# A change to a kernel

A Trainium2 kernel in raw Bass. Each change is traced through the code before it is run; then its result is given, and at the end why.

## The inputs

From the reference program:

~~~python
kernel_name = 'mk_xattn_ffn_d2_seqx_r2_e0c076'
~~~

The reference program's inputs, by name, type and shape:

~~~text
x: float32 [8, 512, 512]
ctx_1024: float32 [8, 77, 512]
mask_BxS2_ik0: int32 [8, 77]
L0_xattn_q_w: float32 [512, 512]
L0_xattn_q_b: float32 [512]
L0_xattn_k_w: float32 [512, 512]
L0_xattn_k_b: float32 [512]
L0_xattn_v_w: float32 [512, 512]
L0_xattn_v_b: float32 [512]
L0_ffn_packed_weight: int32 [65536]
L0_ffn_weight_scale: float32 [1]
L0_ffn_bias: float32 [512]
L1_xattn_Wq: float32 [512, 16, 64]
L1_xattn_bq: float32 [16, 64]
L1_xattn_Wk: float32 [512, 16, 64]
L1_xattn_bk: float32 [16, 64]
L1_xattn_Wv: float32 [512, 16, 64]
L1_xattn_bv: float32 [16, 64]
L1_xattn_Wo: float32 [16, 64, 512]
L1_xattn_bo: float32 [512]
L1_ffn_w_freq_real: float32 [512, 512]
L1_ffn_w_freq_imag: float32 [512, 512]
L1_ffn_bias: float32 [512]
~~~

## The kernel

This version passes the check below. Parts that the changes do not touch are left out, as marked.

~~~python
import numpy as np
import concourse.bass as bass
from concourse import mybir
from contextlib import ExitStack
F32 = mybir.dt.float32
F16 = mybir.dt.float16
BF16 = mybir.dt.bfloat16
I32 = mybir.dt.int32
ALU = mybir.AluOpType
ACT = mybir.ActivationFunctionType
AX = mybir.AxisListType
P = 128
B, S, D = 8, 512, 512
KEYS = 77
ROWS = B * KEYS
NT = S // P
ND = D // P
H0, H1 = 32, 64
D1 = 16 * H1
ND1 = D1 // P
# ... lines 21 to 27 left out
MAGIC = 12582912.0
PS = 256.0
BIG = -1e30
class Count:
    def __init__(self):
        self.base, self.local = 0, 0
# ... lines 34 to 64 stand in the diff
PER_HI = {s: sum(u[0] == s for u in HI_ORDER) for s in STAGES}
class Iteration:
    def __init__(self, i, present):
        self.i, self.present = i, present
        lag = {"W": -1, "X": 0, "Y": 1, "Z": 2}
# ... lines 70 to 75 stand in the diff
            if per.get(s):
                out = out + self.done[s] * per[s]
        return out
    def bank(self, *use):
        k = self.order.index(use)
        return k % 2, self.total(PER) + k
    def hi(self, *use):
        return self.total(PER_HI) + self.hi_order.index(use)
    def unit(self, stage, u):
        k = u + (8 if stage == "Y" and "X" in self.present else 0)
        return self.total({"X": 8, "Y": 8}) + k
# ... lines 87 to 101 left out
def program(nc, x, ctxT, mask, wq0, bq0, wk0, bk0, wv0, bv0, packed, wscale, bf0,
# ... lines 103 to 106 left out
    scr_v1 = nc.dram_tensor("scr_v1", (RC * P, 4, 2 * G * H1), F16, kind="Internal").ap()
    keep = ExitStack()
    with keep:
        def sb(stack, name, shape, dt):
            return stack.enter_context(nc.sbuf_tensor(name, shape, dt))
        k = {}
        k["wq0"] = sb(keep, "wq0_hl", [P, 2, ND, D], F16)
        k["wq1"] = sb(keep, "wq1_hl", [P, 2, ND, D1], F16)
# ... lines 115 to 117 left out
        k["ident"] = sb(keep, "ident", [P, P], F32)
        k["identb"] = sb(keep, "identb", [P, P], BF16)
        k["bq0"] = sb(keep, "bq0_s", [P, ND], F32)
        k["bq1"] = sb(keep, "bq1_s", [P, ND1], F32)
        k["bo"] = sb(keep, "bo_b", [P, D], F32)
        k["bf0"] = sb(keep, "bf0_b", [P, D], F32)
        k["bf1"] = sb(keep, "bf1_b", [P, D], F32)
        k["maskall"] = sb(keep, "maskall", [1, B, KEYS], BF16)
        k["scale"] = sb(keep, "scale", [P, 16], F32)
        k["inv"] = sb(keep, "inv", [P, 16], F32)
        k["factor"] = sb(keep, "factor", [P, 8], F32)
# ... lines 129 to 131 left out
S_CTX, S_WK0, S_WV0, S_WK1A, S_WK1B, S_WV1A, S_WV1B, S_K0, S_V0, S_K1, S_V1, S_WF, S_WQ0, S_WQ1, S_WO, S_M = range(16)
F_E0, F_E1, F_PV0, F_OUT, F_WSC, F_A, F_KV = range(7)
# ... lines 134 to 147 left out
    step(dve.tensor_scalar(k["inv"][:, slot:slot + 1], a, 1.0 / 32.0, None, ALU.mult))
def setup_context(nc, k, ctxT, wk0, bk0, wv0, bv0, wk1, bk1, wv1, bv1, scr_k0, scr_k1, scr_v0, scr_v1):
    here = ExitStack()
    with here:
        def sb(name, shape, dt):
            return here.enter_context(nc.sbuf_tensor(name, shape, dt))
        def sem(name):
            return here.enter_context(nc.semaphore(name))
        stage = sb("a_stage", [P, 2, ND, ROWS], F32)
# ... lines 157 to 172 left out
        W = [(S_CTX, ROWS, ctxT), (S_WK0, D, wk0), (S_WV0, D, wv0), (S_WK1A, D, wk1[:, :, 0:D]), (S_WK1B, D, wk1[:, :, D:D1]),
             (S_WV1A, D, wv1[:, :, 0:D]), (S_WV1B, D, wv1[:, :, D:D1])]
# ... lines 175 to 193 left out
        def _(sp):
            for n, (slot, width, src) in enumerate(W):
                if n >= 2:
                    sp.wait_ge(lo_done, nth[n - 2] + 1)
# ... lines 198 to 248 left out
                step(dve.tensor_tensor(k["factor"][:, F_KV:F_KV + 1], k["inv"][:, S_CTX:S_CTX + 1],
                                       k["inv"][:, slot:slot + 1], ALU.mult))
# ... lines 251 to 350 left out
def setup_weights(nc, k, mask, wq0, bq0, packed, wscale, bf0, wq1, bq1, wo, bo, wf, bf1, dft, eye):
    here = ExitStack()
    with here:
# ... lines 354 to 357 left out
        stage = sb("b_stage", [P, 2, 8 * D], F32)
# ... lines 359 to 368 left out
        bank = here.enter_context(nc.psum_tensor("b_bank", [P, 4, D], F32))
# ... lines 370 to 376 left out
        W = [(S_WF, wf_hl, wf, 2 * ND * D), (S_WQ0, k["wq0"], wq0, ND * D), (S_WQ1, k["wq1"], wq1, ND * D1),
             (S_WO, k["wo"], wo, ND1 * D)]
# ... lines 379 to 405 left out
        def _(dve):
# ... lines 407 to 430 left out
            step(dve.tensor_copy(k["identb"][:, :], k["ident"][:, :]))
# ... lines 432 to 451 left out
            step(dve.tensor_scalar(k["factor"][:, F_A:F_A + 1], k["inv"][:, S_WF:S_WF + 1], 4.0 / D, None, ALU.mult))
            for j in range(ND):
                dve.wait_ge(full, 2 * ND + j + 1)
                dve.tensor_scalar(mf[:, j, :], bank[:, j % 4, :], k["factor"][:, F_A:F_A + 1], None, ALU.mult).then_inc(free, 1)
# ... lines 456 to 462 left out
                    step(dve.tensor_scalar(f, k["inv"][:, a:a + 1], c, None, ALU.mult))
                else:
                    step(dve.tensor_scalar(f, k["inv"][:, a:a + 1], k["inv"][:, b:b + 1], None, ALU.mult))
# ... lines 466 to 473 left out
        def _(act):
            def hi_part(n, slot, src, out):
                act.wait_ge(scale_ready, n + 1)
                act.activation(flat(out, 0), src, ACT.Copy, scale=k["scale"][:, slot:slot + 1]).then_inc(hi_done, 1)
            hi_part(0, S_WF, stage[:, 0, :], wf_hl)
            hi_part(1, S_WQ0, stage[:, 1, 0:ND * D], k["wq0"])
            for j in range(2 * ND):
                act.wait_ge(full, j + 1)
                act.activation(a_hl[:, j // ND, 0, j % ND, :], bank[:, j % 4, :], ACT.Copy, scale=0.25).then_inc(a_hi, 1)
# ... lines 483 to 513 left out
def layers(nc, k, x, scr_k0, scr_k1, scr_v0, scr_v1, out):
    here = ExitStack()
    with here:
        def sb(name, shape, dt):
            return here.enter_context(nc.sbuf_tensor(name, shape, dt))
        def sem(name):
            return here.enter_context(nc.semaphore(name))
        x1 = sb("x1", [P, NT, D], F32)
        x2 = sb("x2", [P, NT, D], F32)
        x2b = sb("x2b", [P, NT, D], F32)
        x3 = sb("x3", [P, NT, D], F32)
        xn = sb("xn", [P, NT, D], F32)
        qi = sb("qi", [P, NT, D], BF16)
        xT = sb("xT", [P, 2, ND, S], F16)
        xT4 = sb("xT4", [P, 2, ND, S], F16)
        qiT = sb("qiT", [P, ND, S], BF16)
        q0T = sb("q0T", [P, 2, ND, S], F16)
        qc = sb("qc", [P, 2, ND1, S], F16)
        prT = sb("prT", [CH, 2, G, 3, S], F16)
        pr = [sb(f"pr{i}", [P, 2, GKP], F32) for i in range(4)]
        kd = sb("kd", [P, 2, ND1, KEYS], F16)
# ... lines 535 to 543 left out
        mean, half = sb("mean", [P, 4, NT], F32), sb("half", [P, 4, NT], F32)
        var, rstd = sb("var", [P, 4, NT], F32), sb("rstd", [P, 4, NT], F32)
        mhalf = sb("mhalf", [P, NT], F32)
        amax, ascale, cscale = sb("amax", [P, NT], F32), sb("ascale", [P, NT], F32), sb("cscale", [P, NT], F32)
        sc = here.enter_context(nc.psum_tensor("scores", [P, 2, 2, D], F32))
        ptb = here.enter_context(nc.psum_tensor("ptb", [P, 2, D], F32))
        wb = here.enter_context(nc.psum_tensor("wb", [P, 2, D], F32))
        dve_step, prep = sem("dve_step"), sem("prep")
        x_loaded, k0_loaded, k1_loaded, v0_loaded, v1_loaded, stored = (sem(n) for n in (
            "x_loaded", "k0_loaded", "k1_loaded", "v0_loaded", "v1_loaded", "stored"))
        k0_ready, k1_ready = sem("k0_ready"), sem("k1_ready")
        bank_full, bank_hi, bank_free = sem("bank_full"), sem("bank_hi"), sem("bank_free")
        scores_full, max_ready, exp_done, sums_ready, probs_ready = (sem(n) for n in (
            "scores_full", "max_ready", "exp_done", "sums_ready", "probs_ready"))
        prT_full, prT_hi, prT_free = sem("prT_full"), sem("prT_hi"), sem("prT_free")
        ln_var = [sem(f"ln_var{i}") for i in range(4)]
        ln_rstd = [sem(f"ln_rstd{i}") for i in range(4)]
        ln_done = [sem(f"ln_done{i}") for i in range(4)]
        x1_biased, x2_biased, x3_biased = sem("x1_biased"), sem("x2_biased"), sem("x3_biased")
        x_v = x.rearrange("b (p t) d -> b p t d", t=NT)
        out_v = out.rearrange("b (p t) d -> b p t d", t=NT)
        PIECES = []
        for hh in range(4):
            r = hh * KEYS
            while r < (hh + 1) * KEYS:
                c = r // CH
                n = min((c + 1) * CH, (hh + 1) * KEYS) - r
# ... lines 571 to 583 stand in the diff
                        sp.dma_start(v0b[r0:r0 + n, c, hh - c, :, :, :].rearrange("p h g d -> p (h g d)"), src).then_inc(v0_loaded, 16)
                    else:
                        src = scr_v1[bass.ds(b * KEYS + k0, n), hh, :]
                        sp.dma_start(v1b[r0:r0 + n, :, :, V1SLOT[hh, c], :].rearrange("p h g d -> p (h g) d"),
                                     src.rearrange("p (q d) -> p q d", d=H1)).then_inc(v1_loaded, 16)
            sp.wait_ge(prep, PREP)
            def body(it, loop):
# ... lines 591 to 606 stand in the diff
            walk(sp, body)
            sp.wait_ge(stored, 16 * B)
        @block.gpsimd
        def _(pool):
# ... lines 611 to 620 left out
            def rstd_of(j, b):
                pool.wait_ge(ln_var[j], b + 1)
                pool.tensor_tensor(rstd[:, j, :], var[:, j, :], mhalf[:, :], ALU.pow).then_inc(ln_rstd[j], 1)
            def normalise(U, n):
                p = pr[n % 4]
                pool.wait_ge(sums_ready, U + 1)
# ... lines 627 to 663 stand in the diff
            act.wait_ge(prep, PREP)
            def hi_part(it, use, o, **kw):
                bank, n = it.bank(*use)
                act.wait_ge(bank_full, n + 1)
                src = wb[:, bank, :]
                if len(o.shape) == 3:
                    src = src.rearrange("p (c n) -> p c n", c=ND)
                act.activation(o, src, **kw).then_inc(bank_hi, 1)
            def transposed(it, stage, t, o):
                hi_part(it, (stage, "t", t), o[:, 0, :, t * P:(t + 1) * P], func=ACT.Copy)
            def exp(it, stage, u):
                U = it.unit(stage, u)
                act.wait_ge(max_ready, U + 1)
                f = F_E0 if stage == "X" else F_E1
                for h in range(8):
                    g, col = h // 4, (h % 4) * KEYS
                    ins = act.activation(pr[u % 4][:, g, col:col + KEYS], sc[:, u % 2, g, col:col + KEYS], ACT.Exp,
                                         bias=bias_e[:, u % 4, h:h + 1], scale=k["factor"][:, f:f + 1],
# ... lines 682 to 688 stand in the diff
                               scale=PS).then_inc(prT_hi, 1)
            def diagonal(layer, it, b):
                kd, kb, n, w = (k0d, k0b, 4, H0) if layer == 0 else (k1d, k1b, 2, H1)
                act.wait_ge(k0_loaded if layer == 0 else k1_loaded, (b + 1) * 16)
                for j in range(n):
                    last = act.activation(kb[j * w:(j + 1) * w, :, :, j, :], kd[j * w:(j + 1) * w, :, :, :], ACT.Copy)
                if layer == 0:
                    act.activation(mrow[:, :, :], k["maskall"][:, bass.ds(b, 1), :].broadcast_to([1, 4, KEYS]), ACT.Copy).then_inc(k0_ready, 1)
                else:
                    last.then_inc(k1_ready, 1)
# ... lines 699 to 734 stand in the diff
            step = Chain(dve, dve_step)
            dve.wait_ge(prep, PREP)
            def ln_stats(j, src, tiles):
                for t in tiles:
                    last = dve.bn_stats(stats[:, j, t, :], src[:, t, :])
                if tiles[-1] == NT - 1:
# ... lines 741 to 749 left out
                    dve.tensor_tensor(var[:, j, :], var[:, j, :], half[:, j, :], ALU.add).then_inc(ln_var[j], 1)
            def ln_apply(j, src, tiles, b, signal=True):
                if tiles[0] == 0:
                    dve.wait_ge(ln_rstd[j], b + 1)
                for t in tiles:
                    ins = dve.tensor_scalar(xn[:, t, :], src[:, t, :], mean[:, j, t:t + 1], rstd[:, j, t:t + 1],
# ... lines 756 to 772 stand in the diff
                src = wb[:, bank, :]
                if len(lo.shape) == 3:
                    src = src.rearrange("p (c n) -> p c n", c=ND)
                if isinstance(bias, float):
                    ins = dve.tensor_tensor(lo, src, hi, ALU.subtract)
                else:
                    ins = dve.scalar_tensor_tensor(out=lo, in0=src, scalar=bias, in1=hi, op0=ALU.add, op1=ALU.subtract)
                ins.then_inc(bank_free, 1)
            def add_to(it, use, o, factor, a):
                bank, n = it.bank(*use)
                dve.wait_ge(bank_full, n + 1)
                dve.scalar_tensor_tensor(out=o, in0=wb[:, bank, :], scalar=factor, in1=a,
                                         op0=ALU.mult, op1=ALU.add).then_inc(bank_free, 1)
            def transposed(it, stage, t, o):
                c = slice(t * P, (t + 1) * P)
                lo_part(it, (stage, "t", t), o[:, 1, :, c], o[:, 0, :, c])
            def four(ap):
                return ap.rearrange("p g (h n) -> p g h n", h=4)
            def maxima(it, stage, u):
                U = it.unit(stage, u)
                dve.wait_ge(scores_full, U + 1)
                s = four(sc[:, u % 2, :, 0:GK])
                m = mx[:, u % 4, :].rearrange("p (g h) -> p g h", g=2)
                step(dve.tensor_reduce(m, s, AX.X, ALU.max))
                f = F_E0 if stage == "X" else F_E1
                dve.tensor_scalar(bias_e[:, u % 4, :], mx[:, u % 4, :], k["factor"][:, f:f + 1], -1.0,
                                  ALU.mult, ALU.mult).then_inc(max_ready, 1)
            def sums(it, stage, u):
                U = it.unit(stage, u)
# ... lines 802 to 808 stand in the diff
                    ins = dve.scalar_tensor_tensor(out=pair[1][:, 3 * g:3 * g + 3], in0=ptb[0:CH, g, 0:3 * P].rearrange("p (c n) -> p c n", c=3),
                                                   scalar=PS, in1=pair[0][:, 3 * g:3 * g + 3], op0=ALU.mult, op1=ALU.subtract)
                ins.then_inc(prT_free, 1)
            f = k["factor"]
            def values0_done(it, t):
                add_to(it, ("X", "pv", t), x1[:, t, :], f[:, F_PV0:F_PV0 + 1], x1[:, t, :])
                dve.wait_ge(bank_free, it.bank("X", "pv", t)[1] + 1)
                ln_stats(1, x1, [t])
            def body(it, loop):
                X, Y, Z, Wb = (it.done[s] for s in "XYZW")
                pres = it.present
# ... lines 820 to 910 stand in the diff
            walk(dve, body)
        @block.tensor
        def _(pe):
            pe.wait_ge(prep, PREP)
            ident, identb = k["ident"], k["identb"]
            def take(it, *use):
                bank, n = it.bank(*use)
# ... lines 918 to 935 stand in the diff
                    ins = products(pe, wb[:, bank, :], lambda h: w[:, h, c, m * P:(m + 1) * P], lambda h: src[:, h, c, :],
# ... lines 937 to 943 stand in the diff
                for gg in range(2):
                    g = 2 * half + gg
                    if stage == "X":
                        o = sc[:, u % 2, gg, 0:GK]
                        pe.matmul(o, ones[:, :], mrow[:, :, :].rearrange("o h n -> o (h n)"), start=True, stop=False)
                        ins = products(pe, o, lambda h: q0T[:, h, g, tok],
                                       lambda h: k0b[:, h, g, :, :].rearrange("p j n -> p (j n)"), False, True)
                    else:
                        for e in range(2):
                            pair = 2 * g + e
# ... lines 954 to 956 left out
            def probs_transpose(it, stage, u):
                U = it.unit(stage, u)
                pe.wait_ge(probs_ready, U + 1)
                if not (isinstance(U, int) and U < 1):
                    pe.wait_ge(prT_free, U)
                for gg in range(2):
                    for c in range(3):
                        ins = pe.transpose(ptb[0:CH, gg, c * P:(c + 1) * P], pr[u % 4][:, gg, c * CH:(c + 1) * CH], ident[:, :])
                ins.then_inc(prT_full, 1)
            def values0(it, t):
                bank = take(it, "X", "pv", t)
                pe.wait_ge(prT_free, it.unit("X", 2 * t + 1) + 1)
                first = True
                for g in range(G):
                    for c in range(3):
                        o = wb[:, bank, g * P + c * H0:g * P + (c + 2) * H0]
                        ins = products(pe, o, lambda h: prT[:, h, g, c, t * P:(t + 1) * P], lambda h: v0b[:, c, :, h, g, :],
                                       first, g == G - 1 and c == 2, skip=True)
                        first = False
# ... lines 976 to 983 stand in the diff
                                   lambda h: prT[:, h, g, c, :], n == 0, n == 1)
# ... lines 985 to 1005 stand in the diff
                ins.then_inc(bank_full, 1)
# ... lines 1007 to 1064 stand in the diff
    c, s = np.cos(a), np.sin(a)
    parts = []
    for m in (c, s, -s):
        hi = m.astype(np.float16)
# ... lines 1069 to 1072 left out
def kernel(**inputs):
# ... lines 1074 to 1112 left out
    for name, v in data.items():
        v = np.ascontiguousarray(v)
        arrays[f"in_{name}"] = v
        args.append(nc.dram_tensor(f"in_{name}", v.shape, mybir.dt.from_np(v.dtype), kind="ExternalInput").ap())
# ... lines 1117 to 1120 left out
~~~

## The check

Each version is built for the chip and then run in the instruction-level simulator with its race detector on. The run must end, and the outputs must be finite and agree with the reference within bounds. A version can fail by a data race, a semaphore race, a deadlock, NaN or inf, wrong values, a read of memory that it has not written, or a refusal by the build. The simulator fills memory that was never written with NaN and refuses most reads of bytes that still belong to an earlier tile.

## Change 1, to the kernel above

~~~diff
--- before.py
+++ after.py
@@ -34,31 +34,17 @@
     def next(self):
         self.local += 1
         return self.base + self.local
-BANK_ORDER = []
-for _s in range(10):
-    if _s < NT:
-        BANK_ORDER.append(("Y", "t", _s))
-    if _s % 2 == 1 and _s < 8:
-        BANK_ORDER.append(("Z", "out", _s // 2))
-    if _s in (4, 6, 8):
-        BANK_ORDER.append(("X", "pv", _s // 2 - 2))
-for _m in range(ND1):
-    BANK_ORDER.append(("Y", "q", _m))
-    if _m == 0:
-        BANK_ORDER.append(("X", "pv", NT - 1))
-    if 3 <= _m < 3 + NT:
-        BANK_ORDER.append(("X", "t", _m - 3))
-for _t in range(NT):
-    BANK_ORDER += [("X", "f", _t), ("Z", "t", _t)]
-F1_STEP = {0: 0, 1: 1, 3: 2, 5: 3}
-T1_STEP = {4: (0, 1), 5: (2, 3)}
-for _s in range(10):
-    if _s in F1_STEP:
-        BANK_ORDER.append(("Z", "f", F1_STEP[_s]))
-    BANK_ORDER += [("W", "t", t) for t in T1_STEP.get(_s, ())]
-    if _s >= 6:
-        BANK_ORDER.append(("W", "q", _s - 6))
-BANK_ORDER += [("Y", "pv", j) for j in range(ND1)]
+A_USES = [[("Y", "t", 0), ("Y", "t", 1)], [("Z", "out", 0)], [("Y", "t", 2), ("Y", "t", 3)], [("Z", "out", 1)],
+          [("X", "pv", 0)], [("Z", "out", 2)], [("X", "pv", 1)], [("Z", "out", 3)],
+          [("X", "pv", 2), ("Y", "q", 0)], [("Y", "q", 1)]]
+M_USES = [("X", "pv", 3), ("Y", "q", 2), ("Z", "t", 0), ("Z", "t", 1), ("Y", "q", 3), ("Z", "t", 2), ("Z", "t", 3), ("Y", "q", 4)]
+B_USES = [[("Y", "q", 5)], [("Y", "q", 6), ("X", "t", 0)], [("Y", "q", 7), ("X", "t", 1)],
+          [("X", "t", 2), ("X", "t", 3), ("Z", "f", 0)], [("X", "f", 0), ("X", "f", 1), ("Z", "f", 1)],
+          [("X", "f", 2), ("X", "f", 3), ("Z", "f", 2)], [("Y", "pv", 0), ("Z", "f", 3)], [("Y", "pv", 1), ("Y", "pv", 2)],
+          [("Y", "pv", 3), ("W", "t", 0), ("W", "t", 1), ("W", "t", 2), ("W", "t", 3)], [("W", "q", 0)]]
+C_USES = [("W", "q", 1), ("Y", "pv", 4), ("W", "q", 2), ("Y", "pv", 5), ("W", "q", 3), ("Y", "pv", 6), ("Y", "pv", 7)]
+BANK_ORDER = sum(A_USES, []) + M_USES + sum(B_USES, []) + C_USES
+AFTER_W = len(BANK_ORDER) - 1 - BANK_ORDER.index(("W", "q", 3))
 HI_ORDER = [u for u in BANK_ORDER if u[:2] in (("Y", "t"), ("Y", "q"), ("Z", "t"), ("W", "t"), ("W", "q"), ("Y", "pv"))]
 STAGES = "XYZW"
 PER = {s: sum(u[0] == s for u in BANK_ORDER) for s in STAGES}
@@ -70,6 +56,8 @@
         self.done = {s: (i - lag[s] if s in present else (0 if isinstance(i, int) and i < lag[s] else B)) for s in STAGES}
         self.order = [u for u in BANK_ORDER if u[0] in present]
         self.hi_order = [u for u in HI_ORDER if u[0] in present]
+    def uses(self, listed):
+        return [u for u in listed if u[0] in self.present]
     def total(self, per):
         out = 0
         for s in STAGES:
@@ -571,13 +559,16 @@
                 PIECES.append((hh, c, r - c * CH, r - hh * KEYS, n))
                 r += n
         V1SLOT = {(0, 0): 0, (1, 0): 1, (1, 1): 3, (2, 1): 4, (2, 2): 6, (3, 2): 7}
+        def unit_place(stage, u):
+            return (u // 2, u % 2) if stage == "X" else (u % NT, u // NT)
         PREP = 7
         block = here.enter_context(nc.Block())
         @block.sync
         def _(sp):
-            def load_kv(layer, b):
+            def load_k(layer, b):
                 scr_k, kl, width = (scr_k0, k0_loaded, 2 * ND * KEYS) if layer == 0 else (scr_k1, k1_loaded, 2 * ND1 * KEYS)
                 sp.dma_start(kd[:, :, :, :].rearrange("p h m n -> p (h m n)")[:, 0:width], scr_k[:, b, :]).then_inc(kl, 16)
+            def load_v(layer, b):
                 for hh, c, r0, k0, n in PIECES:
                     if layer == 0:
                         src = scr_v0[bass.ds(b * KEYS + k0, n), hh, :]
@@ -591,16 +582,22 @@
                 i = it.i
                 if "Y" in it.present:
                     sp.wait_ge(k0_ready, it.done["X"] + 1 if "X" in it.present else B)
+                    load_k(1, it.done["Y"])
                     if not (isinstance(i, int) and i == 1):
                         sp.wait_ge(bank_full, it.bank(*it.order[0])[1])
-                    load_kv(1, it.done["Y"])
+                    load_v(1, it.done["Y"])
                 if "W" in it.present:
+                    if "Y" in it.present:
+                        sp.wait_ge(k1_ready, it.done["Y"] + 1)
+                    elif "X" in it.present:
+                        sp.wait_ge(k0_ready, it.done["X"] + 1)
+                    load_k(0, it.done["W"])
+                    if "X" in it.present:
+                        sp.wait_ge(bank_full, it.bank("X", "pv", NT - 1)[1] + 1)
+                    load_v(0, it.done["W"])
                     if "X" in it.present:
                         sp.wait_ge(bank_free, it.bank("X", "f", NT - 1)[1] + 1)
-                    if "Y" in it.present:
-                        sp.wait_ge(k1_ready, it.done["Y"] + 1)
                     sp.dma_start(x1[:, :, :], x_v[it.done["W"]]).then_inc(x_loaded, 16)
-                    load_kv(0, it.done["W"])
                 if "Z" in it.present:
                     sp.wait_ge(bank_free, it.bank("Z", "f", NT - 1)[1] + 1)
                     sp.dma_start(out_v[it.done["Z"]], x3[:, :, :]).then_inc(stored, 16)
@@ -627,37 +624,36 @@
                 v = p[:, :, 0:GK].rearrange("p g (h n) -> p g h n", h=4)
                 s = sm[:, n % 4, :].rearrange("p (g h u) -> p g h u", g=2, u=1).broadcast_to([P, 2, 4, KEYS])
                 pool.tensor_tensor(v, v, s, ALU.mult).then_inc(probs_ready, 1)
-            def add_bias(o, a, bias, ready, normed, b):
-                for t in range(NT):
-                    if normed is not None:
-                        pool.wait_ge(normed, NT * b + t + 1)
-                    pool.tensor_tensor(o[:, t, :], a[:, t, :], bias[:, :], ALU.add).then_inc(ready, 1)
+            def add_bias(o, a, bias, ready, normed, b, t):
+                if normed is not None:
+                    pool.wait_ge(normed, NT * b + t + 1)
+                pool.tensor_tensor(o[:, t, :], a[:, t, :], bias[:, :], ALU.add).then_inc(ready, 1)
             def body(it, loop):
                 X, Y, Z, Wb = (it.done[s] for s in "XYZW")
-                if "X" in it.present:
+                pres = it.present
+                if "X" in pres:
                     for u in range(8):
                         normalise(it.unit("X", u), u)
-                if "Z" in it.present:
+                if "Z" in pres:
                     rstd_of(3, Z)
-                if "X" in it.present:
-                    rstd_of(1, X)
-                if "Y" in it.present:
-                    if "Z" in it.present:
-                        pool.wait_ge(bank_free, it.bank("Z", "out", NT - 1)[1] + 1)
-                    add_bias(x2b, x2, k["bo"], x2_biased, None, Y)
-                if "X" in it.present:
-                    add_bias(x1, x1, k["bf0"], x1_biased, ln_done[1], X)
-                if "Z" in it.present:
-                    add_bias(x3, x3, k["bf1"], x3_biased, ln_done[3], Z)
-                if "W" in it.present and "Y" not in it.present:
-                    rstd_of(0, Wb)
-                if "Y" in it.present:
-                    for u in range(8):
-                        if u == 1 and "W" in it.present:
-                            rstd_of(0, Wb)
+                for t in range(NT):
+                    if t == 2 and "X" in pres:
+                        rstd_of(1, X)
+                    if "Y" in pres:
+                        if t == 0 and "Z" in pres:
+                            pool.wait_ge(bank_free, it.bank("Z", "out", NT - 1)[1] + 1)
+                        add_bias(x2b, x2, k["bo"], x2_biased, None, Y, t)
+                for u in range(8):
+                    if "Z" in pres and u < NT:
+                        add_bias(x3, x3, k["bf1"], x3_biased, ln_done[3], Z, u)
+                    if u == 6 and "X" in pres:
+                        rstd_of(2, X)
+                    if u == 7 and "W" in pres:
+                        rstd_of(0, Wb)
+                    if "Y" in pres:
                         normalise(it.unit("Y", u), u)
-                if "X" in it.present:
-                    rstd_of(2, X)
+                    if "X" in pres and u < NT:
+                        add_bias(x1, x1, k["bf0"], x1_biased, ln_done[1], X, u)
             walk(pool, body)
         @block.scalar
         def _(act):
@@ -682,7 +678,7 @@
                                          accum_out=sm[:, u % 4, h:h + 1])
                 ins.then_inc(exp_done, 1)
             def prT_high(it, stage, u):
-                U, t, h = it.unit(stage, u), u // 2, u % 2
+                U, (t, h) = it.unit(stage, u), unit_place(stage, u)
                 act.wait_ge(prT_full, U + 1)
                 o = prT[:, 0, 2 * h:2 * h + 2, :, t * P:(t + 1) * P]
                 act.activation(o, ptb[0:CH, :, 0:3 * P].rearrange("p g (c n) -> p g c n", c=3), ACT.Copy,
@@ -699,36 +695,34 @@
             def body(it, loop):
                 X, Y, Z, Wb = (it.done[s] for s in "XYZW")
                 pres = it.present
-                if "Y" in pres:
-                    diagonal(1, it, Y)
+                def high(use):
+                    stage, what, n = use
+                    if what == "t" and stage != "X":
+                        transposed(it, stage, n, xT4 if stage == "Z" else xT)
+                    elif what == "q":
+                        q, bias = (qc, k["bq1"]) if stage == "Y" else (q0T, k["bq0"])
+                        hi_part(it, use, q[:, 0, n, :], func=ACT.Identity, bias=bias[:, n:n + 1])
+                    elif use[:2] == ("Y", "pv"):
+                        hi_part(it, use, qc[:, 0, n, :], func=ACT.Copy)
+                def softmax(stage, listed, s):
+                    if stage in pres and s >= 2:
+                        prT_high(it, stage, s - 2)
+                    if stage in pres and s < 8:
+                        exp(it, stage, s)
+                    for use in it.uses(listed[s]):
+                        high(use)
                 for s in range(10):
-                    if "X" in pres and s < 8:
-                        exp(it, "X", s)
-                    if "Y" in pres and s < NT:
-                        transposed(it, "Y", s, xT)
-                    if "X" in pres and s >= 2:
-                        prT_high(it, "X", s - 2)
-                if "Y" in pres:
-                    for m in range(ND1):
-                        hi_part(it, ("Y", "q", m), qc[:, 0, m, :], func=ACT.Identity, bias=k["bq1"][:, m:m + 1])
-                if "Z" in pres:
-                    for t in range(NT):
-                        transposed(it, "Z", t, xT4)
+                    softmax("X", A_USES, s)
+                    if s == 3 and "Y" in pres:
+                        diagonal(1, it, Y)
+                for use in it.uses(M_USES):
+                    high(use)
                 for s in range(10):
-                    if "Y" in pres and s < 8:
-                        exp(it, "Y", s)
-                    if "W" in pres:
-                        for t in T1_STEP.get(s, ()):
-                            transposed(it, "W", t, xT)
-                        if s >= 6:
-                            hi_part(it, ("W", "q", s - 6), q0T[:, 0, s - 6, :], func=ACT.Identity, bias=k["bq0"][:, s - 6:s - 5])
-                    if "Y" in pres and s >= 2:
-                        prT_high(it, "Y", s - 2)
-                if "W" in pres:
-                    diagonal(0, it, Wb)
-                if "Y" in pres:
-                    for j in range(ND1):
-                        hi_part(it, ("Y", "pv", j), qc[:, 0, j, :], func=ACT.Copy)
+                    softmax("Y", B_USES, s)
+                    if s == 8 and "W" in pres:
+                        diagonal(0, it, Wb)
+                for use in it.uses(C_USES):
+                    high(use)
             walk(act, body)
         @block.vector
         def _(dve):
@@ -756,17 +750,19 @@
                                             ALU.subtract, ALU.mult)
                     if signal:
                         ins.then_inc(ln_done[j], 1)
-                    else:
-                        step(ins)
-            def quantise(t):
-                a, c = amax[:, t:t + 1], cscale[:, t:t + 1]
-                step(dve.tensor_reduce(a, xn[:, t, :], AX.X, ALU.max, apply_absolute_value=True))
-                step(dve.tensor_scalar(a, a, 1e-5, None, ALU.max))
-                step(dve.tensor_scalar(c, a, k["factor"][:, F_WSC:F_WSC + 1], None, ALU.mult))
-                step(dve.reciprocal(ascale[:, t:t + 1], a))
-                step(dve.tensor_scalar(ascale[:, t:t + 1], ascale[:, t:t + 1], 127.0, None, ALU.mult))
-                step(dve.tensor_scalar(xn[:, t, :], xn[:, t, :], ascale[:, t:t + 1], MAGIC, ALU.mult, ALU.add))
-                dve.tensor_scalar(qi[:, t, :], xn[:, t, :], MAGIC, 127.0, ALU.subtract, ALU.min).then_inc(ln_done[1], 1)
+                return ins
+            def quantise(t, b):
+                pair = slice(t, t + 2)
+                step(ln_apply(1, x1, [t, t + 1], b, signal=False))
+                step(dve.tensor_reduce(amax[:, pair], xn[:, pair, :], AX.X, ALU.max, apply_absolute_value=True))
+                step(dve.tensor_scalar(amax[:, pair], amax[:, pair], 1e-5, None, ALU.max))
+                dve.tensor_scalar(cscale[:, pair], amax[:, pair], k["factor"][:, F_WSC:F_WSC + 1], None, ALU.mult)
+                step(dve.reciprocal(ascale[:, pair], amax[:, pair]))
+                step(dve.tensor_scalar(ascale[:, pair], ascale[:, pair], 127.0, None, ALU.mult))
+                for j in (t, t + 1):
+                    ins = dve.tensor_scalar(xn[:, j, :], xn[:, j, :], ascale[:, j:j + 1], MAGIC, ALU.mult, ALU.add)
+                step(ins)
+                dve.tensor_scalar(qi[:, pair, :], xn[:, pair, :], MAGIC, 127.0, ALU.subtract, ALU.min).then_inc(ln_done[1], 2)
             def lo_part(it, use, lo, hi, bias=0.0):
                 bank, n = it.bank(*use)
                 dve.wait_ge(bank_hi, it.hi(*use) + 1)
@@ -802,7 +798,7 @@
                 dve.wait_ge(exp_done, U + 1)
                 dve.reciprocal(sm[:, u % 4, :], sm[:, u % 4, :]).then_inc(sums_ready, 1)
             def prT_low(it, stage, u):
-                U, t, h = it.unit(stage, u), u // 2, u % 2
+                U, (t, h) = it.unit(stage, u), unit_place(stage, u)
                 dve.wait_ge(prT_hi, U + 1)
                 pair = [prT[:, j, 2 * h:2 * h + 2, :, t * P:(t + 1) * P].rearrange("p g c n -> p (g c) n") for j in range(2)]
                 for g in range(2):
@@ -820,91 +816,76 @@
                 if loop:
                     start = step.count.base + step.count.local
                     step.count.base, step.count.local = start + (it.i - loop[0]) * STEPS_PER_ITERATION, 0
+                def low(use):
+                    stage, what, n = use
+                    if use[:2] == ("X", "t"):
+                        bank, before = it.bank(*use)
+                        dve.wait_ge(bank_full, before + 1)
+                        dve.tensor_copy(qiT[:, :, n * P:(n + 1) * P], wb[:, bank, :].bitcast(BF16)[:, 0:D].rearrange(
+                            "p (c n) -> p c n", c=ND)).then_inc(bank_free, 1)
+                    elif what == "t":
+                        transposed(it, stage, n, xT4 if stage == "Z" else xT)
+                    elif what == "q":
+                        q, bias = (qc, k["bq1"]) if stage == "Y" else (q0T, k["bq0"])
+                        lo_part(it, use, q[:, 1, n, :], q[:, 0, n, :], bias[:, n:n + 1])
+                    elif use[:2] == ("X", "pv"):
+                        values0_done(it, n)
+                    elif use[:2] == ("Y", "pv"):
+                        lo_part(it, use, qc[:, 1, n, :], qc[:, 0, n, :])
+                    elif what == "out":
+                        if n == 0 and not (isinstance(Z, int) and Z == 0):
+                            dve.wait_ge(stored, 16 * Z)
+                        dve.wait_ge(x2_biased, NT * Z + n + 1)
+                        add_to(it, use, x3[:, n, :], f[:, F_OUT:F_OUT + 1], x2b[:, n, :])
+                    elif use[:2] == ("X", "f"):
+                        dve.wait_ge(x1_biased, NT * X + n + 1)
+                        if "Y" in pres:
+                            dve.wait_ge(x2_biased, NT * Y + n + 1)
+                        add_to(it, use, x2[:, n, :], cscale[:, n:n + 1], x1[:, n, :])
+                    else:
+                        dve.wait_ge(x3_biased, NT * Z + n + 1)
+                        add_to(it, use, x3[:, n, :], k["inv"][:, S_M:S_M + 1], x3[:, n, :])
+                def softmax(stage, listed, s):
+                    if stage in pres:
+                        if 1 <= s < 9:
+                            sums(it, stage, s - 1)
+                        if s < 8:
+                            maxima(it, stage, s)
+                        if s >= 2:
+                            prT_low(it, stage, s - 2)
+                    for use in it.uses(listed[s]):
+                        low(use)
                 for s in range(10):
-                    if "X" in pres and s < 8:
-                        maxima(it, "X", s)
-                    if "Y" in pres and s < NT:
-                        transposed(it, "Y", s, xT)
-                    if "X" in pres and 1 <= s < 9:
-                        sums(it, "X", s - 1)
-                    if "Z" in pres and s % 2 == 1 and s < 8:
-                        t = s // 2
-                        if t == 0 and not (isinstance(Z, int) and Z == 0):
-                            dve.wait_ge(stored, 16 * Z)
-                        dve.wait_ge(x2_biased, NT * Z + t + 1)
-                        add_to(it, ("Z", "out", t), x3[:, t, :], f[:, F_OUT:F_OUT + 1], x2b[:, t, :])
-                    if "X" in pres:
-                        if s >= 2:
-                            prT_low(it, "X", s - 2)
-                        if s in (4, 6, 8):
-                            values0_done(it, s // 2 - 2)
-                    if "Z" in pres and s >= 8:
-                        if s == 8:
-                            dve.wait_ge(bank_free, it.bank("Z", "out", NT - 1)[1] + 1)
-                        ln_stats(3, x3, [2 * s - 16, 2 * s - 15])
-                for m in range(ND1):
-                    if "Y" in pres:
-                        lo_part(it, ("Y", "q", m), qc[:, 1, m, :], qc[:, 0, m, :], k["bq1"][:, m:m + 1])
-                    if "X" in pres:
-                        if m == 0:
-                            values0_done(it, NT - 1)
-                        if 2 <= m < 2 + NT:
-                            ln_apply(1, x1, [m - 2], X, signal=False)
-                            quantise(m - 2)
-                        if 3 <= m < 3 + NT:
-                            t = m - 3
-                            bank, n = it.bank("X", "t", t)
-                            dve.wait_ge(bank_full, n + 1)
-                            dve.tensor_copy(qiT[:, :, t * P:(t + 1) * P], wb[:, bank, :].bitcast(BF16)[:, 0:D].rearrange(
-                                "p (c n) -> p c n", c=ND)).then_inc(bank_free, 1)
-                    if "Z" in pres and m >= 6:
-                        if m == 6 and "X" in pres:
+                    softmax("X", A_USES, s)
+                    if "Z" in pres and s == 8:
+                        dve.wait_ge(bank_free, it.bank("Z", "out", NT - 1)[1] + 1)
+                        ln_stats(3, x3, list(range(NT)))
+                    if "Z" in pres and s == 9:
+                        ln_apply(3, x3, list(range(NT)), Z)
+                for n, use in enumerate(M_USES):
+                    if use[0] in pres:
+                        low(use)
+                    if "X" in pres and n == 4:
+                        quantise(0, X)
+                for s in range(10):
+                    if "W" in pres and s == 8:
+                        if "X" in pres:
                             dve.wait_ge(ln_done[1], NT * (X + 1))
-                        ln_apply(3, x3, [2 * m - 12, 2 * m - 11], Z)
-                for t in range(NT):
-                    if "X" in pres:
-                        dve.wait_ge(x1_biased, NT * X + t + 1)
-                        if "Y" in pres:
-                            dve.wait_ge(x2_biased, NT * Y + t + 1)
-                        add_to(it, ("X", "f", t), x2[:, t, :], cscale[:, t:t + 1], x1[:, t, :])
-                    if "Z" in pres:
-                        transposed(it, "Z", t, xT4)
-                for s in range(10):
-                    if "Y" in pres and s < 8:
-                        maxima(it, "Y", s)
-                    if "Z" in pres and s in F1_STEP:
-                        t = F1_STEP[s]
-                        dve.wait_ge(x3_biased, NT * Z + t + 1)
-                        add_to(it, ("Z", "f", t), x3[:, t, :], k["inv"][:, S_M:S_M + 1], x3[:, t, :])
-                    if "Y" in pres and 1 <= s < 9:
-                        sums(it, "Y", s - 1)
-                    if "W" in pres:
-                        if s == 1:
-                            dve.wait_ge(x_loaded, 16 * (Wb + 1))
-                        if s in (1, 2):
-                            ln_stats(0, x1, [2 * s - 2, 2 * s - 1])
-                        if s == 3:
-                            if "Z" in pres:
-                                dve.wait_ge(bank_full, it.bank("Z", "t", NT - 1)[1] + 1)
-                            ln_apply(0, x1, list(range(NT)), Wb)
-                        for t in T1_STEP.get(s, ()):
-                            transposed(it, "W", t, xT)
-                        if s >= 6:
-                            lo_part(it, ("W", "q", s - 6), q0T[:, 1, s - 6, :], q0T[:, 0, s - 6, :], k["bq0"][:, s - 6:s - 5])
-                    if "Y" in pres and s >= 2:
-                        prT_low(it, "Y", s - 2)
-                if "X" in pres:
-                    dve.wait_ge(bank_free, it.bank("X", "f", NT - 1)[1] + 1)
-                    if "W" in pres:
-                        dve.wait_ge(bank_full, it.bank("W", "t", NT - 1)[1] + 1)
-                for j in range(ND1):
-                    if "Y" in pres:
-                        lo_part(it, ("Y", "pv", j), qc[:, 1, j, :], qc[:, 0, j, :])
-                    if "X" in pres:
-                        if j < 4:
-                            ln_stats(2, x2, [j])
-                        else:
-                            ln_apply(2, x2, [j - 4], X)
+                        ln_apply(0, x1, list(range(NT)), Wb)
+                    softmax("Y", B_USES, s)
+                    if "X" in pres and s == 0:
+                        quantise(2, X)
+                    if "X" in pres and s == 5:
+                        dve.wait_ge(bank_free, it.bank("X", "f", NT - 1)[1] + 1)
+                        ln_stats(2, x2, list(range(NT)))
+                    if "W" in pres and s == 7:
+                        dve.wait_ge(x_loaded, 16 * (Wb + 1))
+                        ln_stats(0, x1, list(range(NT)))
+                for n, use in enumerate(C_USES):
+                    if use[0] in pres:
+                        low(use)
+                    if "X" in pres and n < NT:
+                        ln_apply(2, x2, [n], X)
                 if loop:
                     assert step.count.local == STEPS_PER_ITERATION, step.count.local
                     step.count.base, step.count.local = start + (loop[1] - loop[0]) * STEPS_PER_ITERATION, 0
@@ -918,18 +899,18 @@
                 if not (isinstance(n, int) and n < 2):
                     pe.wait_ge(bank_free, n - 1)
                 return bank
-            def transpose_tiles(it, stage, j, b, tiles):
-                for t in tiles:
-                    bank = take(it, stage, "t", t)
-                    pe.wait_ge(ln_done[j], NT * b + t + 1)
-                    for c in range(ND):
-                        if stage == "X":
-                            ins = pe.transpose(wb[:, bank, :].bitcast(BF16)[:, c * P:(c + 1) * P], qi[:, t, c * P:(c + 1) * P], identb[:, :])
-                        else:
-                            ins = pe.transpose(wb[:, bank, c * P:(c + 1) * P], xn[:, t, c * P:(c + 1) * P], ident[:, :])
-                    ins.then_inc(bank_full, 1)
-            def project(it, stage, m, w, cols, src, what="q"):
-                bank = take(it, stage, what, m)
+            def transpose_tile(it, stage, t):
+                j = "WXYZ".index(stage)
+                bank = take(it, stage, "t", t)
+                pe.wait_ge(ln_done[j], NT * it.done[stage] + t + 1)
+                for c in range(ND):
+                    if stage == "X":
+                        ins = pe.transpose(wb[:, bank, :].bitcast(BF16)[:, c * P:(c + 1) * P], qi[:, t, c * P:(c + 1) * P], identb[:, :])
+                    else:
+                        ins = pe.transpose(wb[:, bank, c * P:(c + 1) * P], xn[:, t, c * P:(c + 1) * P], ident[:, :])
+                ins.then_inc(bank_full, 1)
+            def project(it, stage, m, w, src):
+                bank = take(it, stage, "q", m)
                 if m == 0:
                     pe.wait_ge(bank_free, it.bank(stage, "t", NT - 1)[1] + 1)
                 for c in range(ND):
@@ -937,7 +918,7 @@
                                    c == 0, c == ND - 1)
                 ins.then_inc(bank_full, 1)
             def scores(it, stage, u):
-                U, t, half = it.unit(stage, u), u // 2, u % 2
+                U, (t, half) = it.unit(stage, u), unit_place(stage, u)
                 if not (isinstance(U, int) and U < 2):
                     pe.wait_ge(exp_done, U - 1)
                 tok = slice(t * P, (t + 1) * P)
@@ -976,8 +957,8 @@
                 ins.then_inc(bank_full, 1)
             def values1(it, pair):
                 bank = take(it, "Y", "pv", pair)
-                if pair == 0:
-                    pe.wait_ge(prT_free, it.unit("Y", 7) + 1)
+                if pair % 4 == 0:
+                    pe.wait_ge(prT_free, it.unit("Y", pair + 3) + 1)
                 g, e = pair // 2, pair % 2
                 for n, (c, slot) in enumerate(((0, 0), (1, 2)) if e == 0 else ((1, 4), (2, 6))):
                     ins = products(pe, wb[:, bank, :], lambda h: v1b[:, h, g, slot:slot + 2, :].rearrange("p s d -> p (s d)"),
@@ -985,21 +966,21 @@
                 ins.then_inc(bank_full, 1)
             def output(it, t):
                 bank = take(it, "Z", "out", t)
+                if t == 0:
+                    pe.wait_ge(bank_free, it.bank(*it.order[0])[1])
                 for j in range(ND1):
                     ins = products(pe, wb[:, bank, :], lambda h: qc[:, h, j, t * P:(t + 1) * P], lambda h: k["wo"][:, h, j, :],
                                    j == 0, j == ND1 - 1)
                 ins.then_inc(bank_full, 1)
             def ffn0(it, t):
                 bank = take(it, "X", "f", t)
-                if t == 0:
-                    pe.wait_ge(bank_free, it.bank("X", "t", NT - 1)[1] + 1)
+                pe.wait_ge(bank_free, it.bank("X", "t", t)[1] + 1)
                 for c in range(ND):
                     ins = pe.matmul(wb[:, bank, :], qiT[:, c, t * P:(t + 1) * P], k["tern"][:, c, :], start=c == 0, stop=c == ND - 1)
                 ins.then_inc(bank_full, 1)
             def ffn1(it, t):
                 bank = take(it, "Z", "f", t)
-                if t == 0:
-                    pe.wait_ge(bank_free, it.bank("Z", "t", NT - 1)[1] + 1)
+                pe.wait_ge(bank_free, it.bank("Z", "t", t)[1] + 1)
                 for c in range(ND):
                     ins = products(pe, wb[:, bank, :], lambda h: xT4[:, h, c, t * P:(t + 1) * P], lambda h: k["m"][:, h, c, :],
                                    c == 0, c == ND - 1)
@@ -1007,58 +988,51 @@
             def body(it, loop):
                 X, Y, Z, Wb = (it.done[s] for s in "XYZW")
                 pres = it.present
+                def fill(use):
+                    stage, what, n = use
+                    if what == "t":
+                        transpose_tile(it, stage, n)
+                    elif what == "q":
+                        project(it, stage, n, *((k["wq1"], xT) if stage == "Y" else (k["wq0"], xT)))
+                    elif what == "out":
+                        output(it, n)
+                    elif what == "pv":
+                        (values0 if stage == "X" else values1)(it, n)
+                    else:
+                        (ffn0 if stage == "X" else ffn1)(it, n)
+                def softmax(stage, listed, s):
+                    if stage in pres:
+                        if s + 1 < 8:
+                            if stage == "Y" and s + 1 == NT:
+                                pe.wait_ge(bank_free, it.bank("Y", "q", ND1 - 1)[1] + 1)
+                            scores(it, stage, s + 1)
+                        if s >= 2:
+                            probs_transpose(it, stage, s - 2)
+                    for use in it.uses(listed[s]):
+                        fill(use)
                 if "X" in pres:
                     pe.wait_ge(k0_ready, X + 1)
-                    pe.wait_ge(v0_loaded, 16 * len(PIECES) * (X + 1))
-                    pe.wait_ge(bank_free, it.bank(*it.order[0])[1])
-                if "Z" in pres and "X" not in pres:
-                    pe.wait_ge(bank_free, it.bank(*it.order[0])[1])
+                    later = 0 if isinstance(it.i, int) and it.i < 2 else AFTER_W
+                    pe.wait_ge(bank_free, it.bank(*it.order[0])[1] - later)
+                    scores(it, "X", 0)
                 for s in range(10):
-                    if "X" in pres and s < 8:
-                        scores(it, "X", s)
-                    if "Y" in pres and s < NT:
-                        transpose_tiles(it, "Y", 2, Y, [s])
-                    if "Z" in pres and s % 2 == 1 and s < 8:
-                        output(it, s // 2)
-                    if "X" in pres:
-                        if s >= 2:
-                            probs_transpose(it, "X", s - 2)
-                        if s in (4, 6, 8):
-                            values0(it, s // 2 - 2)
-                for m in range(ND1):
-                    if "Y" in pres:
-                        project(it, "Y", m, k["wq1"], D1, xT)
-                    if "X" in pres:
-                        if m == 0:
-                            values0(it, NT - 1)
-                        if 3 <= m < 3 + NT:
-                            transpose_tiles(it, "X", 1, X, [m - 3])
-                for t in range(NT):
-                    if "X" in pres:
-                        ffn0(it, t)
-                    if "Z" in pres:
-                        transpose_tiles(it, "Z", 3, Z, [t])
+                    if s == 4 and "X" in pres:
+                        pe.wait_ge(v0_loaded, 16 * len(PIECES) * (X + 1))
+                    softmax("X", A_USES, s)
+                for use in it.uses(M_USES):
+                    fill(use)
                 if "Y" in pres:
                     pe.wait_ge(k1_ready, Y + 1)
-                    pe.wait_ge(v1_loaded, 16 * len(PIECES) * (Y + 1))
+                    pe.wait_ge(bank_free, it.bank("Y", "q", 3)[1] + 1)
+                    scores(it, "Y", 0)
                 for s in range(10):
-                    if "Y" in pres and s < 8:
-                        if s == 0:
-                            pe.wait_ge(bank_free, it.bank("Y", "q", ND1 - 1)[1] + 1)
-                        scores(it, "Y", s)
-                    if "Z" in pres and s in F1_STEP:
-                        ffn1(it, F1_STEP[s])
-                    if "W" in pres:
-                        transpose_tiles(it, "W", 0, Wb, T1_STEP.get(s, ()))
-                        if s >= 6:
-                            project(it, "W", s - 6, k["wq0"], D, xT)
-                    if "Y" in pres and s >= 2:
-                        probs_transpose(it, "Y", s - 2)
-                if "Y" in pres:
-                    for j in range(ND1):
-                        values1(it, j)
+                    if s == 6 and "Y" in pres:
+                        pe.wait_ge(v1_loaded, 16 * len(PIECES) * (Y + 1))
+                    softmax("Y", B_USES, s)
+                for use in it.uses(C_USES):
+                    fill(use)
             walk(pe, body)
-STEPS_PER_ITERATION = 4 * 3 + 2 * 8 + NT * 7
+STEPS_PER_ITERATION = 4 * 3 + 2 * 8 + NT // 2 * 6
 def constants():
     n = np.arange(D)
     a = 2.0 * np.pi * ((n[:, None] * n[None, :]) % D) / D
~~~

### Trace

1. The hunks in order.
- BANK_ORDER is rebuilt from A_USES, M_USES, B_USES and C_USES, AFTER_W is new, and `uses` filters a list by stage.
- `unit_place` is new: Y units walk t first, then half.
- sync: `load_kv` is split and its waits move (kd, v0b, v1b, x1).
- gpsimd: biases are interleaved with normalise, and rstd_of calls move.
- scalar: prT_high now precedes exp; `diagonal` moves to s==3 and s==8.
- vector: `quantise` works on pairs and increments ln_done[1] by 2; `low` dispatches; the LN work moves.
- tensor: `fill` dispatches, scores are issued one step early, and waits are changed in values1, output, ffn0 and ffn1.
- STEPS_PER_ITERATION changes.

2. Are the lists complete, and does bank parity survive? X has pv 4, t 4, f 4 = 12. Y has t 4, q 8, pv 8 = 20. Z has out 4, t 4, f 4 = 12. W has t 4, q 4 = 8. All are even, so `k % 2` starts each iteration at bank 0 after an odd-bank use in every subset of stages. `take` waits for bank_free >= n-1, which frees use n-2, the same bank. PE, ACT and DVE all walk A, M, B, C in that order, so bank_full and bank_free count the same uses, and bank_hi those in HI_ORDER, in the same order.

3. Does the softmax order deadlock? PE issues scores 0, then at s=0 scores 1. At s=4, scores 5 waits exp_done for unit 3, issued by ACT at s=3. probs_transpose 2 needs normalise 2, fed by DVE `sums` 2 at s=3, and prT_free for unit 1, also DVE s=3. ACT at s=4 waits prT_full of unit 2, then exp 4 needs maxima 4, which DVE reaches after sums 3. At s=9 only unit 7's transpose remains. No cycle.

4. With prT_high first, are pr and sm reused safely? exp 4 writes pr[0]; prT_high 2 has already waited for transposes through unit 2, including unit 0, and that transpose waited for the pool. bias_e[0] is rewritten by maxima 4 after sums 3 saw exp 3. Closed by `act.wait_ge(prT_full, U + 1)` and the exp_done wait.

5. Does Y's new unit order match its readers? Units 0..3 are half 0 for tokens 0..3, using g 0,1 and pairs 0..3. scores Y 0 waits for q3 freed; unit 4 is issued at s=3 after the wait for q7, filled at s=2. values1 pair 0 at s=6 waits for unit 3, whose prT_low is DVE s=5; pair 4 waits for unit 7 (DVE s=9) and sits in C. Pairs 0..3 overwrite qc 0..3 only after bank_full of Y pv 0, which PE fills behind scores 7; half 1 reads qc 4..7. The remaining operand lines of scores are left out; the printed `pair = 2 * g + e` agrees.

6. qc is also Z's input. Could Y q0 at A s=8 overwrite it too soon? The last output is at s=7, and ACT writes qc only after bank_full of Y q0. The Trainium skill's tensor page says matmuls start and complete in program order, so the outputs have read. Conversely, `output` at t==0 waits for every bank_free of the earlier iterations, covering Y pv 7.

7. AFTER_W: after W q3 come Y pv 6 and 7, so it is 2. With i >= 2 the previous iteration had Y, and first-2 means W q3 is freed and q0T complete. For i=0 or 1 there is no earlier Y, and `later` is 0. The symbolic iterations take 2; the walk ranges are left out, but the symbolic i must exceed 1 for all four stages to be present.

8. DMA buffers. load_k(1) waits k0_ready X+1, so ACT has read kd. load_k(0) waits k1_ready Y+1, or k0_ready X+1 at i=0. load_v(1) waits bank_full for all previous uses; load_v(0) waits for X pv 3. x1 waits for X f3 freed, which itself follows x1_biased. At i=-1 nothing precedes the loads. `diagonal(0)` overwrites k0b and mrow after ACT's own X exps, which follow all X scores. v0_loaded is awaited before the first pv at s=4, v1_loaded before Y pv 0.

9. xn passes through four norms. ln_apply 3 at A s=9 follows the Y t3 low, so PE has read. quantise(0) comes after M index 4; Z t0,t1 are at 2 and 3 and drained. quantise(2) at B s=0 follows Z t2,t3. ln_apply 0 at B s=8 waits ln_done[1]; ln_apply 2 in C follows the W t lows at s=8. Each tile is drained before rewrite.

10. Pool order. Could rstd_of block a normalise that DVE needs? rstd 3 follows X normalise 7; ln_var[3] is set at DVE s=8, and rstd is read at s=9. rstd 1 needs ln_stats at M index 0 and is read at index 4. rstd 2 at u=6 needs DVE s=5. rstd 0 at u=7 needs x stats at s=7 and precedes ln_apply 0 at s=8; normalise 6, ahead of it, needs sums 6 at s=7. DVE's X f3 at s=5 needs x1_biased at u=3, whose normalise 3 needs sums 3 at s=4. Z f0..3 at s=3,4,5,6 need u=0..3. All flow.

11. x2b: the pool reads x2 with no direct wait, but its prior rstd_of(2) waited for ln_var[2], issued after all x2 writes. It writes x2b after Z out 3 freed the old contents. X f0 rewrites x2 only after x2_biased.

12. quantise steps: ln_apply, reduce, max, reciprocal, multiply, last MAGIC op = 6 per pair, 12 in all, matching `NT // 2 * 6`. cscale carries no step, but the next stepped reciprocal follows it on a strict FIFO and X f reads it far later. The pair's increment of 2 still brings ln_done[1] to 4 per batch; t=0 waits 1 and gets 2, safely late. The skill's overview states compute increments as 1, leaving a small doubt about legality; `then_inc` takes a count as an argument.

13. qiT and xT4: the narrowed waits of ffn0 and ffn1 cover exactly column tile t, the only slice each reads. x3 is refilled after `stored`, and its bias waits ln_done[3] per tile.

14. The riskiest new access is Y pv writing qc close behind the second-half scores; it is closed by PE order behind bank_full. No fault is left, and the remaining doubt is the increment of 2 and unseen lines. The forecast is that the run ends with correct values.

Verdict before the run: it passes the check (chance of passing: 83 in 100).

### Result

The version passed the check.

## Why change 1 passed

A near version failed with a data race:

~~~text
RaceCondition: Single-core race (core 0)
WRITE(kd) without proper synchronization with prior op WRITE(kd) that updates k0_loaded to 16, but this WRITE only waited on k0_loaded >= 0. Both are SDMA packets (numbered per (queue, engine) ring, over the whole run, in the order their producers registered them): prior is packets on HWDGE queue of SP (qSPDynamicHW) engines 0,1,2,3,4,5,6,7,8,9,10,11,12,13,14,15 (#12 on engine 0); current is packets on HWDGE queue of SP (qSPDynamicHW) engines 0,1,2,3,4,5,6,7,8,9,10,11,12,13,14,15 (#20 on engine 0): same ring (engine 0), but no packet from #12 up to (not including) #20 carries DMB or WB, and a  [cut]
[cut]
~~~

From that version to this one:

~~~diff
--- before.py
+++ after.py
@@ -590,4 +590,6 @@
                     if "Y" in it.present:
                         sp.wait_ge(k1_ready, it.done["Y"] + 1)
+                    elif "X" in it.present:
+                        sp.wait_ge(k0_ready, it.done["X"] + 1)
                     load_k(0, it.done["W"])
                     if "X" in it.present:
~~~

The easiest place to break is `kd` on the trip with i=0. Stages X and W are present there and Y is not. The trip with i=-1 has already sent `load_k(0, ...)` into `kd` for batch 0, and i=0 sends batch 1 into the same bytes. The `k1_ready` wait is skipped without Y. In the earlier kernel the load stood behind the `bank_free` wait for `("X", "f", NT - 1)`; the change moves it ahead of that wait.

The line that holds is `sp.wait_ge(k0_ready, it.done["X"] + 1)` under `elif "X" in it.present`. At i=0 it waits for 1. That increment is attached to the `mrow` activation in `diagonal(0, ...)`, which follows ACT's wait for `k0_loaded` 16 and the copies out of `kd`. So the first load has landed and been read.

The near version lacks only those two lines. Its message names two writes of `kd`: the prior takes `k0_loaded` to 16, the later waited only for 0. That fits the loads of i=-1 and i=0. The deciding rule, from the message and the Trainium skill's DMA page, is that one queue or engine does not order two DMAs that write the same bytes; a completion wait does. When Y is present, `k1_ready` gives that order.

The trace in hindsight. Step 8 decided it: it covers "or k0_ready X+1 at i=0", the line whose absence raced in the near version. It gave the wait without stating that i=-1 had written the same `kd`. Step 14 instead ranked the writes to `qc` as riskiest; the runs show the `kd` load was a place where one missing wait fails.

Recounted: even use totals 12, 20, 12 and 8, `AFTER_W` 2, and 12 quantise steps.

The result settles step 12's doubt about an increment of 2 for the build and simulator only; a chip was not run. Step 5 leaned in part on left-out operand lines of `scores`, and step 7 on left-out walk ranges. The pass agrees with both.

To carry over. When a load is moved ahead of a wait in a pipelined kernel, check each prologue trip where a stage is absent: the reused buffer needs a remaining wait that covers both the earlier load's completion and its last reader.
